# Triple-buffered product PSUM and x staging, single transpose and pair buffers, respaced transpose tasks, and first-row split moved to the vector engine

A Trainium2 kernel in raw Bass, reviewed for correctness before it was run.

## The reference

~~~python
import numpy as np
import jax
import jax.numpy as jnp
def _softmax(x, axis=-1):
    return jax.nn.softmax(x, axis=axis)
def _gelu(x):
    return jax.nn.gelu(x, approximate=True)
def _silu(x):
    return jax.nn.silu(x)
def _sigmoid(x):
    return jax.nn.sigmoid(x)
def _layernorm(x, axis=-1, eps=1e-05):
    m = jnp.mean(x, axis=axis, keepdims=True)
    v = jnp.var(x, axis=axis, keepdims=True)
    return (x - m) / jnp.sqrt(v + eps)
def _scatter_add(tgt, idx, src, axis=0):
    return tgt.at[idx].add(src)
def _segment_sum(src, seg, n):
    return jax.ops.segment_sum(src, seg, n)
kernel_name = 'mk_rec_standalone_d1_rec_r8_e64205'
def setup_inputs(seed: int=0):
    np.random.seed(seed)
    _w = jnp.asarray
    def _rec_inputs():
        import jax
        import jax.numpy as jnp
        _rk = jax.random.key(seed)
        r_inputs = -0.000718957 + 1.00057 * jax.random.normal(jax.random.fold_in(_rk, 1), (2048, 40, 64), jnp.float32)
        return r_inputs
    r_inputs = _rec_inputs()
    def _L0_rec_setup():
        import jax, jax.numpy as jnp
        import numpy as np
        B, N, E = (1024, 40, 64)
        P = N * (N - 1) // 2
        def _pair_indices(n):
            row, col = ([], [])
            for i in range(n - 1):
                for j in range(i + 1, n):
                    row.append(i)
                    col.append(j)
            return (np.asarray(row), np.asarray(col))
        key = jax.random.key(seed)
        k1, k2 = jax.random.split(key)
        inputs = jax.random.normal(k1, (B, N, E), dtype=jnp.float32)
        std = float(np.sqrt(2.0 / (E + E)))
        param = jax.random.normal(k2, (E, P, E), dtype=jnp.float32) * std
        return {'inputs': inputs, 'param': param}
    _L0_rec_all = _L0_rec_setup()
    _L0_rec_in = {k: v for k, v in _L0_rec_all.items() if k in ('param',)}
    del _L0_rec_all
    return {'r_inputs': r_inputs, 'L0_rec_param': _L0_rec_in['param']}
def reference(r_inputs, L0_rec_param):
    import jax
    import jax.numpy as jnp
    def _L0_rec_ref(inputs, param):
        import jax, jax.numpy as jnp
        import numpy as np
        B, N, E = (1024, 40, 64)
        P = N * (N - 1) // 2
        def _pair_indices(n):
            row, col = ([], [])
            for i in range(n - 1):
                for j in range(i + 1, n):
                    row.append(i)
                    col.append(j)
            return (np.asarray(row), np.asarray(col))
        n = inputs.shape[1]
        rowidx, colidx = _pair_indices(n)
        p = inputs[:, rowidx]
        q = inputs[:, colidx]
        out = jnp.einsum('bie,fie,bif->bi', p, param, q)
        return out[:, None, :]
    y = _L0_rec_ref(r_inputs, L0_rec_param)
    return y
_drawn_inputs = setup_inputs
def setup_inputs(seed=0):
    import zlib
    import numpy as np
    out = dict(_drawn_inputs(seed))
    spreads = {}
    factors = {}
    for name, (base, spread) in spreads.items():
        noise = np.random.default_rng([zlib.crc32(name.encode()), seed]).standard_normal(out[name].shape)
        drawn = base * np.exp(spread * noise) if base else spread * noise
        out[name] = jnp.asarray(drawn.astype(out[name].dtype))
    for name, factor in factors.items():
        out[name] = (out[name] * factor).astype(out[name].dtype)
    return out
~~~

## The kernel before

This version passed the check below.

~~~python
from contextlib import ExitStack
import concourse.bass as bass
from concourse import mybir
from concourse.alu_op_type import AluOpType as ALU
F32 = mybir.dt.float32
F32R = mybir.dt.float32r
ACT = mybir.ActivationFunctionType
P = 128
BLK = 8
NJ = BLK // 2
BANK = 512
HALF = 1024
NC = HALF // BANK
LAST = [(2, 6), (3, 7)]
RECT = [(j, d) for j in range(NJ) for d in range(BLK) if (j, d) not in LAST] + LAST
DIAG = [(0, 1), (0, 2), (0, 3), (0, 4), (0, 5), (0, 6), (0, 7), (1, 4), (1, 3), (1, 6), (1, 5), (1, 7),
        (2, 5), (2, 7)] + LAST
def last_use(units, what, value):
    return max([s for s, u in enumerate(units) if u[what] == value], default=-1)
def build(nc, x, w, out):
    B, N, E = x.shape
    NPAIR = w.shape[1]
    assert E * 2 == P and N % BLK == 0 and B % HALF == 0 and NPAIR == N * (N - 1) // 2
    ROWS = N // BLK
    HALVES = B // HALF
    UR, UD = len(RECT), len(DIAG)
    WJ = BLK * 2 * E
    NG = -(-NPAIR // P)
    def pair(n, m):
        return n * (2 * N - n - 1) // 2 + m - n - 1
    def row_of(half, mb):
        return half * ROWS + ROWS - 1 - mb
    def first_block(half, mb):
        return half * ROWS * (ROWS + 1) // 2 + sum(r + 1 for r in range(mb + 1, ROWS))
    def first_unit(half, mb):
        return sum(first_unit_rows(r) for _ in range(half) for r in range(ROWS)) + sum(
            first_unit_rows(r) for r in range(mb + 1, ROWS))
    def first_unit_rows(r):
        return r * UR + UD
    NK = first_block(HALVES, ROWS - 1)
    tasks, slot_tasks = [], {}
    def add_tasks(place, new):
        for i, t in new:
            slot_tasks.setdefault((place, i), []).append(len(tasks))
            tasks.append(t)
    def x_tasks(xb, half):
        return [("x", xb, half, c, j) for c in range(NC) for j in range(NJ)]
    low = {g: min(m // BLK for n in range(N) for m in range(n + 1, N) if pair(n, m) // P == g) for g in range(NG)}
    def done_groups(half, mb):
        return [(g, half) for g in sorted(low, reverse=True) if low[g] == mb]
    diag_groups = {}
    add_tasks("start", [(0, t) for t in x_tasks(ROWS - 1, 0) + x_tasks(ROWS - 2, 0)])
    for half in range(HALVES):
        if half == 0:
            new = [t for xb in range(ROWS - 3, -1, -1) for t in x_tasks(xb, 0)]
            add_tasks(("first", 0), [(1 + i // 2, t) for i, t in enumerate(new)])
        else:
            add_tasks(("first", half), [(1 + i, t) for i, t in enumerate(x_tasks(0, half))])
        for mb in range(ROWS - 1, -1, -1):
            new = x_tasks(mb + 1, half + 1) if mb + 1 < ROWS and half + 1 < HALVES else []
            groups = done_groups(half, mb + 1) if mb + 1 < ROWS else done_groups(half - 1, 0) if half else []
            diag_groups[half, mb] = groups
            assert len(groups) <= 2
            add_tasks(("diag", half, mb), [(i // 2, t) for i, t in enumerate(new)])
            new = [("out", g, h, c, 0) for g, h in groups for c in range(NC)]
            add_tasks(("diag", half, mb), [(NJ + i * NJ // len(new), t) for i, t in enumerate(new)])
    diag_groups["end"] = done_groups(HALVES - 1, 0)
    add_tasks("end", [(0, ("out", g, h, c, 0)) for g, h in diag_groups["end"] for c in range(NC)])
    task_no = {t: i for i, t in enumerate(tasks)}
    out_order = [(t[1], t[2]) for t in tasks if t[0] == "out" and t[3] == 0]
    x_order = [(t[1], t[2]) for t in tasks if t[0] == "x" and t[3:] == (0, 0)]
    def segments(g):
        runs = []
        for n in range(N):
            a, b = max(pair(n, n + 1), g * P), min(pair(n, n + 1) + N - 1 - n, (g + 1) * P)
            if a < b:
                runs.append((a - g * P, n, n + 1 + a - pair(n, n + 1), b - a))
        return runs
    def width(g):
        return min(P, NPAIR - g * P)
    with ExitStack() as ctx:
        def sb(name, shape, dt=F32):
            return ctx.enter_context(nc.sbuf_tensor(name, shape, dt))
        def sem(name):
            return ctx.enter_context(nc.semaphore(name))
        xT = sb("xT", [P, (N // 2) * HALF])
        stack = sb("stack", [P, BLK, HALF], F32R)
        w_raw = sb("w_raw", [P, 2, WJ])
        w_hi = sb("w_hi", [P, NJ, WJ], F32R)
        w_lo = sb("w_lo", [P, NJ, WJ], F32R)
        x_dup = sb("x_dup", [P, 2, HALF])
        x_nat = sb("x_nat", [P, NC, BANK // P, BLK * E])
        prod = sb("prod", [P, 4, HALF])
        o_blk = sb("o_blk", [P, BANK])
        o_pair = sb("o_pair", [P, 2, HALF])
        o_nat = sb("o_nat", [P, HALF // P, P])
        ident = sb("ident", [P, P])
        pick = sb("pick", [P, 64])
        psT = ctx.enter_context(nc.psum_tensor("psT", [P, 2, NC * BANK], F32))
        psO = ctx.enter_context(nc.psum_tensor("psO", [P, BANK], F32))
        psX = ctx.enter_context(nc.psum_tensor("psX", [P, 2, BANK], F32))
        scratch = nc.dram_tensor("scratch", [N, N, B], F32, kind="Internal").ap()
        const_zero = sem("const_zero")
        const_ready = sem("const_ready")
        x_nat_ready = [sem(f"x_nat_ready{c}") for c in range(NC)]
        turned = sem("turned")
        turn_out = sem("turn_out")
        x_dup_ready = [sem(f"x_dup_ready{i}") for i in range(2)]
        stack_hi_ready = sem("stack_hi_ready")
        stack_ready = sem("stack_ready")
        w_raw_ready = [sem(f"w_raw_ready{i}") for i in range(2)]
        w_hi_ready = sem("w_hi_ready")
        w_ready = sem("w_ready")
        t_ready = sem("t_ready")
        prod_ready = sem("prod_ready")
        sums_ready = sem("sums_ready")
        sums_out = sem("sums_out")
        scratch_ready = sem("scratch_ready")
        o_pair_ready = [sem(f"o_pair_ready{i}") for i in range(2)]
        stored = sem("stored")
        def o_pair_loads(o):
            return 16 * sum(len(segments(out_order[i][0])) for i in range(o % 2, o + 1, 2))
        block = ctx.enter_context(nc.Block())
        def rect_blocks(eng, half, mb):
            k, u, start = first_block(half, mb), first_unit(half, mb), 0
            if mb == ROWS - 1:
                yield k, u, mb - 1, True
                start = 1
            if mb - start == 1:
                yield k + start, u + start * UR, mb - 1 - start, False
            elif mb > start:
                with eng.Fori(start, mb) as i:
                    yield k + i, u + i * UR, i * -1 + (mb - 1), False
        @block.tensor
        def _(pe):
            def turn(t):
                kind, a, half, c, j = tasks[t]
                if t >= 2:
                    pe.wait_ge(turn_out, t - 1)
                if kind == "x":
                    if j == 0:
                        pe.wait_ge(x_nat_ready[c], 16 * (x_order.index((a, half)) + 1))
                    for q in range(4):
                        mm = pe.transpose(psX[:, t % 2, q * P:(q + 1) * P], x_nat[:, c, q, j * P:(j + 1) * P], ident[:, :])
                else:
                    o, n = out_order.index((a, half)), width(a)
                    if c == 0:
                        pe.wait_ge(o_pair_ready[o % 2], o_pair_loads(o))
                    for q in range(4):
                        b0 = c * BANK + q * P
                        mm = pe.transpose(psX[:, t % 2, q * n:(q + 1) * n], o_pair[0:n, o % 2, b0:b0 + P], ident[0:n, 0:n])
                mm.then_inc(turned, 1)
            def sum_group(units, first_pos, seen, last):
                for s in (first_pos, first_pos + 1):
                    j, dm = units[s]
                    for c in range(NC):
                        q = 2 * (dm % 2) + c
                        r = 8 * j + dm // 2
                        mm = pe.matmul(psO[32 * q:32 * q + 32, :], pick[:, 32 - r:64 - r],
                                       prod[:, s % 4, c * BANK:(c + 1) * BANK],
                                       start=q not in seen, stop=last and s == first_pos + 1 or last and dm % 2 == 0)
                        seen.add(q)
                if last:
                    mm.then_inc(sums_ready, 1)
            def one_block(units, k, u, place, stack_count, head):
                seen = set()
                for i in range(len(units) // 2):
                    for s in (2 * i, 2 * i + 1):
                        j, dm = units[s]
                        if all(v[0] != j for v in units[:s]):
                            pe.wait_ge(w_ready, k * NJ + (j + 1))
                        if all(v[1] != dm for v in units[:s]):
                            pe.wait_ge(stack_ready, stack_count + dm + 1)
                        if not (head and s < 2):
                            pe.wait_ge(prod_ready, u + (s - 1))
                        for c in range(NC):
                            t = psT[:, s % 2, c * BANK:(c + 1) * BANK]
                            xs = stack[:, dm, c * BANK:(c + 1) * BANK]
                            pe.matmul(t, w_hi[:, j, dm * P:(dm + 1) * P], xs, start=True, stop=False)
                            mm = pe.matmul(t, w_lo[:, j, dm * P:(dm + 1) * P], xs, start=False, stop=True)
                        mm.then_inc(t_ready, 1)
                    if i > 0:
                        if i == 1 and not head:
                            pe.wait_ge(sums_out, k)
                        sum_group(units, 2 * i - 2, seen, False)
                    elif not head:
                        sum_group(RECT, UR - 2, {0, 1, 2, 3}, True)
                    for t in slot_tasks.get((place, i), []):
                        turn(t)
            pe.wait_ge(const_ready, 4)
            for t in slot_tasks["start", 0]:
                turn(t)
            for half in range(HALVES):
                for mb in range(ROWS - 1, -1, -1):
                    count = BLK * row_of(half, mb)
                    for k, u, nb, peeled in rect_blocks(pe, half, mb):
                        one_block(RECT, k, u, ("first", half) if peeled else None, count, peeled and half == 0)
                    one_block(DIAG, first_block(half, mb) + mb, first_unit(half, mb) + mb * UR,
                              ("diag", half, mb), count, False)
            pe.wait_ge(prod_ready, first_unit(HALVES, ROWS - 1))
            sum_group(RECT, UR - 2, {0, 1, 2, 3}, True)
            for t in slot_tasks["end", 0]:
                turn(t)
        @block.vector
        def _(dve):
            dve.memset(ident[:, :], 0.0).then_inc(const_zero, 1)
            dve.memset(pick[:, :], 0.0).then_inc(const_zero, 1)
            dve.wait_ge(const_zero, 2)
            dve.memset(pick[0:64, 32:33], 1.0).then_inc(const_ready, 1)
            dve.memset(pick[64:128, 36:37], 1.0).then_inc(const_ready, 1)
            def one_block(units, u, nb):
                at = [(nb * NJ + j) * HALF for j in range(NJ)]
                if not isinstance(nb, int):
                    at = [dve.snap(a) for a in at]
                for s, (j, dm) in enumerate(units):
                    dve.wait_ge(t_ready, u + (s + 1))
                    dve.tensor_tensor(prod[:, s % 4, :], psT[:, s % 2, :],
                                      xT[:, bass.ds(at[j], HALF)], ALU.mult).then_inc(prod_ready, 1)
            for half in range(HALVES):
                for mb in range(ROWS - 1, -1, -1):
                    for k, u, nb, peeled in rect_blocks(dve, half, mb):
                        xb = ROWS - 2 if peeled else 0
                        dve.wait_ge(turn_out, task_no["x", xb, half, NC - 1, NJ - 1] + 1)
                        one_block(RECT, u, nb)
                    one_block(DIAG, first_unit(half, mb) + mb * UR, mb)
        END = float("inf")
        def stack_pos(dm):
            return max(last_use(DIAG, 1, d) for d in range(dm + 1))
        def follow(units, place, diag, k, more):
            work = []
            if more:
                work += [(last_use(units, 0, j) + 0.6, "w", j) for j in range(NJ)]
                if diag:
                    work += [(stack_pos(dm) + 0.5, "stack", dm) for dm in range(BLK)]
            work += [(2 * i + 1.8, "turn", t) for (p, i), ts in slot_tasks.items() if p == place and p for t in ts]
            work.append((1.7, "sums", 0))
            return sorted(work)
        @block.scalar
        def _(act):
            def split_w(k, u_free, j):
                act.wait_ge(w_raw_ready[j % 2], (k * 2 + (j // 2 + 1)) * 64)
                if u_free is not None:
                    act.wait_ge(t_ready, u_free)
                act.activation(w_hi[:, j, :].rearrange("p (m a e) -> p m a e", a=2, e=E),
                               w_raw[:, j % 2, :].rearrange("p (a m e) -> p m a e", a=2, e=E),
                               ACT.Copy).then_inc(w_hi_ready, 1)
            def split_x(row, u_free, dm):
                act.wait_ge(x_dup_ready[dm % 2], 32 * (BLK // 2 * row + dm // 2 + 1))
                if u_free is not None:
                    act.wait_ge(t_ready, u_free)
                act.activation(stack[:, dm, :], x_dup[:, dm % 2, :], ACT.Copy).then_inc(stack_hi_ready, 1)
            def take_turned(t):
                kind, a, half, c, j = tasks[t]
                if kind == "x":
                    if half > 0:
                        act.wait_ge(prod_ready, first_unit(half - 1, a) + first_unit_rows(a))
                    dst = xT[:, (a * NJ + j) * HALF + c * BANK:(a * NJ + j) * HALF + (c + 1) * BANK]
                    src = psX[:, t % 2, :]
                else:
                    o, n = out_order.index((a, half)), width(a)
                    if o > 0:
                        act.wait_ge(stored, 16 * o)
                    dst = o_nat[:, 4 * c:4 * c + 4, 0:n]
                    src = psX[:, t % 2, 0:4 * n].rearrange("p (q n) -> p q n", n=n)
                act.wait_ge(turned, t + 1)
                act.activation(dst, src, ACT.Copy).then_inc(turn_out, 1)
            def take_sums(k):
                act.wait_ge(sums_ready, k + 1)
                act.wait_ge(scratch_ready, k * 64)
                act.activation(o_blk[:, :], psO[:, :], ACT.Copy).then_inc(sums_out, 1)
            def one_block(units, k, u, place, diag, row, head=False, more=True):
                for pos, what, i in follow(units, place, diag, k, more):
                    if what == "w":
                        split_w(k + 1, u + (last_use(units, 0, i) + 1), i)
                    elif what == "stack":
                        split_x(row + 1, u + (last_use(units, 1, i) + 1), i)
                    elif what == "turn":
                        take_turned(i)
                    elif not head:
                        if place == ("first", 0):
                            raise AssertionError
                        take_sums(k - 1)
            turns = slot_tasks["start", 0]
            for t in turns[:8]:
                take_turned(t)
            split_w(0, None, 0)
            for t in turns[8:]:
                take_turned(t)
            for dm in range(BLK):
                split_x(0, None, dm)
            for j in range(1, NJ):
                split_w(0, None, j)
            for half in range(HALVES):
                for mb in range(ROWS - 1, -1, -1):
                    row = row_of(half, mb)
                    for k, u, nb, peeled in rect_blocks(act, half, mb):
                        one_block(RECT, k, u, ("first", half) if peeled else None, False, row, head=peeled and half == 0)
                    k = first_block(half, mb) + mb
                    one_block(DIAG, k, first_unit(half, mb) + mb * UR, ("diag", half, mb), True, row, more=k + 1 < NK)
            take_sums(NK - 1)
            for t in slot_tasks["end", 0]:
                take_turned(t)
        @block.gpsimd
        def _(pool):
            pool.wait_ge(const_zero, 2)
            pool.affine_select(out=ident[:, :], in_=ident[:, :], compare_op=ALU.not_equal, fill=1.0, base=0,
                               pattern=[[-1, P]], channel_multiplier=1).then_inc(const_ready, 2)
            def split_w(k, j, stacks_before=None):
                pool.wait_ge(w_hi_ready, k * NJ + (j + 1))
                if stacks_before is not None:
                    pool.wait_ge(stack_ready, stacks_before)
                pool.tensor_tensor(w_lo[:, j, :].rearrange("p (m a e) -> p m a e", a=2, e=E),
                                   w_raw[:, j % 2, :].rearrange("p (a m e) -> p m a e", a=2, e=E),
                                   w_hi[:, j, :].bitcast(F32).rearrange("p (m a e) -> p m a e", a=2, e=E),
                                   ALU.subtract).then_inc(w_ready, 1)
            def split_x(row, dm, slots_before=None):
                pool.wait_ge(stack_hi_ready, BLK * row + dm + 1)
                if slots_before is not None:
                    pool.wait_ge(w_ready, slots_before)
                pool.tensor_tensor(stack[64:128, dm, :], x_dup[64:128, dm % 2, :], stack[64:128, dm, :].bitcast(F32),
                                   ALU.subtract).then_inc(stack_ready, 1)
            def diag_block(k, row):
                before, slots = "w", k * NJ + NJ
                for pos, what, i in follow(DIAG, None, True, k, True):
                    if what == "w":
                        split_w(k + 1, i, BLK * (row + 1) + stacks if before == "stack" else None)
                        slots += 1
                    elif what == "stack":
                        split_x(row + 1, i, slots if before == "w" else None)
                        stacks = i + 1
                    else:
                        continue
                    before = what
            split_w(0, 0)
            for dm in range(BLK):
                split_x(0, dm, 1 if dm == 0 else None)
            for j in range(1, NJ):
                split_w(0, j, BLK if j == 1 else None)
            for half in range(HALVES):
                for mb in range(ROWS - 1, -1, -1):
                    for k, u, nb, peeled in rect_blocks(pool, half, mb):
                        for j in range(NJ):
                            split_w(k + 1, j)
                    k = first_block(half, mb) + mb
                    if k + 1 < NK:
                        diag_block(k, row_of(half, mb))
        @block.sync
        def _(sp):
            blocks = [(half, mb, nb) for half in range(HALVES) for mb in range(ROWS - 1, -1, -1)
                      for nb in list(range(mb - 1, -1, -1)) + [mb]]
            def load_w(k, j):
                half, mb, nb = blocks[k]
                if 4 * k + j >= 2:
                    sp.wait_ge(w_ready, 4 * k + j - 1)
                d0 = 2 * j + 1 if nb == mb else 0
                for a in range(2):
                    i = pair(BLK * nb + 2 * j + a, BLK * mb + d0)
                    for r in range(2):
                        sp.dma_start(w_raw[64 * r:64 * r + 64, j % 2, (a * BLK + d0) * E:(a + 1) * BLK * E],
                                     w[:, i:i + BLK - d0, :].rearrange("f i e -> f (i e)")).then_inc(w_raw_ready[j % 2], 16)
            def load_x(xb, half, c):
                o = x_order.index((xb, half))
                if o > 0:
                    pxb, ph = x_order[o - 1]
                    sp.wait_ge(turned, task_no["x", pxb, ph, c, NJ - 1] + 1)
                b0 = half * HALF + c * BANK
                sp.dma_start(x_nat[:, c, :, :],
                             x[b0:b0 + BANK, BLK * xb:BLK * xb + BLK, :].rearrange("(t p) n e -> p t (n e)", p=P)
                             ).then_inc(x_nat_ready[c], 16)
            def dup_x(row, dm):
                half, mb = row // ROWS, ROWS - 1 - row % ROWS
                if BLK * row + dm >= 2:
                    sp.wait_ge(stack_ready, BLK * row + dm - 1)
                if dm == 0:
                    sp.wait_ge(turn_out, task_no["x", mb, half, NC - 1, NJ - 1] + 1)
                a = dm % 2
                col = (NJ * mb + dm // 2) * HALF
                for r in range(2):
                    sp.dma_start(x_dup[64 * r:64 * r + 64, dm % 2, :],
                                 xT[64 * a:64 * a + 64, col:col + HALF]).then_inc(x_dup_ready[dm % 2], 16)
            def write_sums(k):
                half, mb, nb = blocks[k]
                sp.wait_ge(sums_out, k + 1)
                for q in range(4):
                    a, c = q // 2, q % 2
                    b0 = half * HALF + c * BANK
                    dst = scratch[BLK * nb:BLK * nb + BLK, BLK * mb:BLK * mb + BLK, b0:b0 + BANK]
                    sp.dma_start(dst.rearrange("n (d a) b -> n d a b", a=2)[:, :, a, :],
                                 o_blk[32 * q:32 * q + 32, :]).then_inc(scratch_ready, 16)
            def load_pairs(o, k_last):
                g, half = out_order[o]
                sp.wait_ge(scratch_ready, 64 * (k_last + 1))
                if o >= 2:
                    pg, ph = out_order[o - 2]
                    sp.wait_ge(turned, task_no["out", pg, ph, NC - 1, 0] + 1)
                for p0, n, m, cnt in segments(g):
                    sp.dma_start(o_pair[p0:p0 + cnt, o % 2, :],
                                 scratch[n, m:m + cnt, half * HALF:(half + 1) * HALF]).then_inc(o_pair_ready[o % 2], 16)
            def store(o):
                g, half = out_order[o]
                sp.wait_ge(turn_out, task_no["out", g, half, NC - 1, 0] + 1)
                sp.dma_start(out[half * HALF:(half + 1) * HALF, 0, P * g:P * g + width(g)].rearrange("(t p) i -> p t i", p=P),
                             o_nat[:, :, 0:width(g)]).then_inc(stored, 16)
            load_x(ROWS - 1, 0, 0)
            load_x(ROWS - 1, 0, 1)
            load_w(0, 0)
            load_w(0, 1)
            load_x(ROWS - 2, 0, 0)
            load_x(ROWS - 2, 0, 1)
            xs = iter(x_order[2:])
            dup_x(0, 0)
            dup_x(0, 1)
            for dm in range(2, BLK):
                dup_x(0, dm)
            load_w(0, 2)
            load_w(0, 3)
            for k, (half, mb, nb) in enumerate(blocks):
                diag, peeled = nb == mb, k == first_block(half, ROWS - 1)
                units = DIAG if diag else RECT
                place = ("diag", half, mb) if diag else ("first", half) if peeled else None
                row = row_of(half, mb)
                work = []
                if k + 1 < NK:
                    work += [(-3, "w", 0), (-3, "w", 1)]
                    work += [(last_use(units, 0, j) + 0.65, "w", j + 2) for j in range(2)]
                    if diag:
                        work += [(-2, "dup", 0), (-2, "dup", 1)]
                        work += [(stack_pos(dm) + 0.55, "dup", dm + 2) for dm in range(BLK - 2)]
                if k > 0:
                    work.append((1.75, "sums", k - 1))
                for (p, i), ts in slot_tasks.items():
                    if p == place and p:
                        for t in ts:
                            kind, g, h, c, j = tasks[t]
                            if kind == "out" and c == 1:
                                o = out_order.index((g, h))
                                early = -0.5 if mb > 0 else 1.76
                                work.append((early, "pairs", o))
                                work.append((2 * i + 1.9, "store", o))
                if nb == max(mb - 1, 0) and not diag or mb == 0:
                    if mb + 1 < ROWS and half + 1 < HALVES:
                        work += [(-1, "x", (mb + 1, half + 1, c)) for c in range(NC)]
                if diag and mb == 0 and half + 1 < HALVES:
                    work += [(50, "x", (0, half + 1, c)) for c in range(NC)]
                if k == 0:
                    for xb in range(ROWS - 3, -1, -1):
                        for c in range(NC):
                            before = task_no["x", xb + 1, 0, c, NJ - 1]
                            at = next((i for (p, i), ts in slot_tasks.items() if p == place and before in ts), -1)
                            work.append((2 * at + 1.95, "x", (xb, 0, c)))
                for pos, what, i in sorted(work, key=lambda v: v[0]):
                    if what == "w":
                        load_w(k + 1, i)
                    elif what == "dup":
                        dup_x(row + 1, i)
                    elif what == "sums":
                        write_sums(i)
                    elif what == "pairs":
                        load_pairs(i, k - 2 if pos < 1.75 else k - 1)
                    elif what == "store":
                        store(i)
                    else:
                        load_x(*i)
            write_sums(NK - 1)
            for g, h in diag_groups["end"]:
                load_pairs(out_order.index((g, h)), NK - 1)
            for g, h in diag_groups["end"]:
                store(out_order.index((g, h)))
            sp.wait_ge(stored, 16 * len(out_order))
def kernel(r_inputs, L0_rec_param):
    import numpy as np
    import concourse.bacc as bacc
    from concourse.bass_utils import run_bass_kernel_spmd
    nc = bacc.Bacc("TRN2", target_bir_lowering=False, num_devices=1)
    x = np.ascontiguousarray(r_inputs)
    w = np.ascontiguousarray(L0_rec_param)
    x_ap = nc.dram_tensor("x", x.shape, F32, kind="ExternalInput").ap()
    w_ap = nc.dram_tensor("w", w.shape, F32, kind="ExternalInput").ap()
    out_ap = nc.dram_tensor("out", (x.shape[0], 1, w.shape[1]), F32, kind="ExternalOutput").ap()
    build(nc, x_ap, w_ap, out_ap)
    r = run_bass_kernel_spmd(nc, [{"x": x, "w": w}], core_ids=[0])
    return r.results[0]["out"]
~~~

## The change

The author wants the tensor engine to run further ahead of the vector engine by giving the unit products three two-bank PSUM slots instead of two. The two banks are one from cutting the transpose buffer to one bank, with the initial transposes borrowing the still idle product banks, and the one bank that was unused before. The x staging buffer grows to three slots and is prefetched one block earlier, paid for by a single output-pair buffer. Transposes are spread to at most one per unit, and the vector engine takes the first row's low-part subtraction so that startup no longer queues behind GpSimd.

~~~diff
--- before.py
+++ after.py
@@ -24,8 +24,9 @@
     ROWS = N // BLK
     HALVES = B // HALF
     UR, UD = len(RECT), len(DIAG)
     WJ = BLK * 2 * E
+    ND = 3
     NG = -(-NPAIR // P)
     def pair(n, m):
         return n * (2 * N - n - 1) // 2 + m - n - 1
     def row_of(half, mb):
@@ -52,19 +53,18 @@
     add_tasks("start", [(0, t) for t in x_tasks(ROWS - 1, 0) + x_tasks(ROWS - 2, 0)])
     for half in range(HALVES):
         if half == 0:
             new = [t for xb in range(ROWS - 3, -1, -1) for t in x_tasks(xb, 0)]
-            add_tasks(("first", 0), [(1 + i // 2, t) for i, t in enumerate(new)])
+            add_tasks(("first", 0), [(2 + i, t) for i, t in enumerate(new)])
         else:
-            add_tasks(("first", half), [(1 + i, t) for i, t in enumerate(x_tasks(0, half))])
+            add_tasks(("first", half), [(2 * i + 3, t) for i, t in enumerate(x_tasks(0, half))])
         for mb in range(ROWS - 1, -1, -1):
             new = x_tasks(mb + 1, half + 1) if mb + 1 < ROWS and half + 1 < HALVES else []
             groups = done_groups(half, mb + 1) if mb + 1 < ROWS else done_groups(half - 1, 0) if half else []
             diag_groups[half, mb] = groups
-            assert len(groups) <= 2
-            add_tasks(("diag", half, mb), [(i // 2, t) for i, t in enumerate(new)])
+            add_tasks(("diag", half, mb), [(i + 1, t) for i, t in enumerate(new)])
             new = [("out", g, h, c, 0) for g, h in groups for c in range(NC)]
-            add_tasks(("diag", half, mb), [(NJ + i * NJ // len(new), t) for i, t in enumerate(new)])
+            add_tasks(("diag", half, mb), [(10 + i, t) for i, t in enumerate(new)])
     diag_groups["end"] = done_groups(HALVES - 1, 0)
     add_tasks("end", [(0, ("out", g, h, c, 0)) for g, h in diag_groups["end"] for c in range(NC)])
     task_no = {t: i for i, t in enumerate(tasks)}
     out_order = [(t[1], t[2]) for t in tasks if t[0] == "out" and t[3] == 0]
@@ -87,26 +87,31 @@
         stack = sb("stack", [P, BLK, HALF], F32R)
         w_raw = sb("w_raw", [P, 2, WJ])
         w_hi = sb("w_hi", [P, NJ, WJ], F32R)
         w_lo = sb("w_lo", [P, NJ, WJ], F32R)
-        x_dup = sb("x_dup", [P, 2, HALF])
+        x_dup = sb("x_dup", [P, ND, HALF])
         x_nat = sb("x_nat", [P, NC, BANK // P, BLK * E])
         prod = sb("prod", [P, 4, HALF])
         o_blk = sb("o_blk", [P, BANK])
-        o_pair = sb("o_pair", [P, 2, HALF])
+        o_pair = sb("o_pair", [P, HALF])
         o_nat = sb("o_nat", [P, HALF // P, P])
         ident = sb("ident", [P, P])
         pick = sb("pick", [P, 64])
-        psT = ctx.enter_context(nc.psum_tensor("psT", [P, 2, NC * BANK], F32))
+        psT = ctx.enter_context(nc.psum_tensor("psT", [P, 3, NC * BANK], F32))
         psO = ctx.enter_context(nc.psum_tensor("psO", [P, BANK], F32))
-        psX = ctx.enter_context(nc.psum_tensor("psX", [P, 2, BANK], F32))
+        psX = ctx.enter_context(nc.psum_tensor("psX", [P, BANK], F32))
+        N_START = len(slot_tasks["start", 0])
+        def turn_bank(t):
+            return psT[:, t % 6 // 2, t % 2 * BANK:(t % 2 + 1) * BANK] if t < N_START else psX[:, :]
+        def turn_before(t):
+            return t - 6 if t < N_START else t - 1 if t > N_START else -1
         scratch = nc.dram_tensor("scratch", [N, N, B], F32, kind="Internal").ap()
         const_zero = sem("const_zero")
         const_ready = sem("const_ready")
         x_nat_ready = [sem(f"x_nat_ready{c}") for c in range(NC)]
         turned = sem("turned")
         turn_out = sem("turn_out")
-        x_dup_ready = [sem(f"x_dup_ready{i}") for i in range(2)]
+        x_dup_ready = [sem(f"x_dup_ready{i}") for i in range(ND)]
         stack_hi_ready = sem("stack_hi_ready")
         stack_ready = sem("stack_ready")
         w_raw_ready = [sem(f"w_raw_ready{i}") for i in range(2)]
         w_hi_ready = sem("w_hi_ready")
@@ -115,12 +120,12 @@
         prod_ready = sem("prod_ready")
         sums_ready = sem("sums_ready")
         sums_out = sem("sums_out")
         scratch_ready = sem("scratch_ready")
-        o_pair_ready = [sem(f"o_pair_ready{i}") for i in range(2)]
+        o_pair_ready = sem("o_pair_ready")
         stored = sem("stored")
         def o_pair_loads(o):
-            return 16 * sum(len(segments(out_order[i][0])) for i in range(o % 2, o + 1, 2))
+            return 16 * sum(len(segments(out_order[i][0])) for i in range(o + 1))
         block = ctx.enter_context(nc.Block())
         def rect_blocks(eng, half, mb):
             k, u, start = first_block(half, mb), first_unit(half, mb), 0
             if mb == ROWS - 1:
@@ -130,26 +135,31 @@
                 yield k + start, u + start * UR, mb - 1 - start, False
             elif mb > start:
                 with eng.Fori(start, mb) as i:
                     yield k + i, u + i * UR, i * -1 + (mb - 1), False
+        rect_slots = [s % 3 for s in range(UR)]
+        diag_slots = {True: [(s + 2) % 3 for s in range(UD)], False: [s % 3 for s in range(UD)]}
+        def tail(slots):
+            return {v: max(s for s in range(len(slots)) if slots[s] == v) - len(slots) for v in range(3)}
+        either_tail = {v: max(tail(rect_slots)[v], tail(diag_slots[True])[v]) for v in range(3)}
         @block.tensor
         def _(pe):
             def turn(t):
                 kind, a, half, c, j = tasks[t]
-                if t >= 2:
-                    pe.wait_ge(turn_out, t - 1)
+                if turn_before(t) >= 0:
+                    pe.wait_ge(turn_out, turn_before(t) + 1)
                 if kind == "x":
                     if j == 0:
                         pe.wait_ge(x_nat_ready[c], 16 * (x_order.index((a, half)) + 1))
                     for q in range(4):
-                        mm = pe.transpose(psX[:, t % 2, q * P:(q + 1) * P], x_nat[:, c, q, j * P:(j + 1) * P], ident[:, :])
+                        mm = pe.transpose(turn_bank(t)[:, q * P:(q + 1) * P], x_nat[:, c, q, j * P:(j + 1) * P], ident[:, :])
                 else:
                     o, n = out_order.index((a, half)), width(a)
                     if c == 0:
-                        pe.wait_ge(o_pair_ready[o % 2], o_pair_loads(o))
+                        pe.wait_ge(o_pair_ready, o_pair_loads(o))
                     for q in range(4):
                         b0 = c * BANK + q * P
-                        mm = pe.transpose(psX[:, t % 2, q * n:(q + 1) * n], o_pair[0:n, o % 2, b0:b0 + P], ident[0:n, 0:n])
+                        mm = pe.transpose(turn_bank(t)[:, q * n:(q + 1) * n], o_pair[0:n, b0:b0 + P], ident[0:n, 0:n])
                 mm.then_inc(turned, 1)
             def sum_group(units, first_pos, seen, last):
                 for s in (first_pos, first_pos + 1):
                     j, dm = units[s]
@@ -161,43 +171,51 @@
                                        start=q not in seen, stop=last and s == first_pos + 1 or last and dm % 2 == 0)
                         seen.add(q)
                 if last:
                     mm.then_inc(sums_ready, 1)
-            def one_block(units, k, u, place, stack_count, head):
+            def one_block(units, k, u, slots, before, place, stack_count, head):
                 seen = set()
-                for i in range(len(units) // 2):
-                    for s in (2 * i, 2 * i + 1):
-                        j, dm = units[s]
-                        if all(v[0] != j for v in units[:s]):
-                            pe.wait_ge(w_ready, k * NJ + (j + 1))
-                        if all(v[1] != dm for v in units[:s]):
-                            pe.wait_ge(stack_ready, stack_count + dm + 1)
-                        if not (head and s < 2):
+                for s, (j, dm) in enumerate(units):
+                    if all(v[0] != j for v in units[:s]):
+                        pe.wait_ge(w_ready, k * NJ + (j + 1))
+                    if all(v[1] != dm for v in units[:s]):
+                        pe.wait_ge(stack_ready, stack_count + dm + 1)
+                    last = max([v for v in range(s) if slots[v] == slots[s]], default=None)
+                    if last is None and before is not None:
+                        last = before[slots[s]]
+                    if last is not None:
+                        pe.wait_ge(prod_ready, u + (last + 1))
+                    elif s < 3:
+                        pe.wait_ge(turn_out, N_START)
+                    for c in range(NC):
+                        t = psT[:, slots[s], c * BANK:(c + 1) * BANK]
+                        xs = stack[:, dm, c * BANK:(c + 1) * BANK]
+                        pe.matmul(t, w_hi[:, j, dm * P:(dm + 1) * P], xs, start=True, stop=False)
+                        mm = pe.matmul(t, w_lo[:, j, dm * P:(dm + 1) * P], xs, start=False, stop=True)
+                    mm.then_inc(t_ready, 1)
+                    if s % 2 == 1:
+                        if s > 1:
                             pe.wait_ge(prod_ready, u + (s - 1))
-                        for c in range(NC):
-                            t = psT[:, s % 2, c * BANK:(c + 1) * BANK]
-                            xs = stack[:, dm, c * BANK:(c + 1) * BANK]
-                            pe.matmul(t, w_hi[:, j, dm * P:(dm + 1) * P], xs, start=True, stop=False)
-                            mm = pe.matmul(t, w_lo[:, j, dm * P:(dm + 1) * P], xs, start=False, stop=True)
-                        mm.then_inc(t_ready, 1)
-                    if i > 0:
-                        if i == 1 and not head:
-                            pe.wait_ge(sums_out, k)
-                        sum_group(units, 2 * i - 2, seen, False)
-                    elif not head:
-                        sum_group(RECT, UR - 2, {0, 1, 2, 3}, True)
-                    for t in slot_tasks.get((place, i), []):
+                            if s == 3 and not head:
+                                pe.wait_ge(sums_out, k)
+                            sum_group(units, s - 3, seen, False)
+                        elif not head:
+                            pe.wait_ge(prod_ready, u)
+                            sum_group(RECT, UR - 2, {0, 1, 2, 3}, True)
+                    for t in slot_tasks.get((place, s), []):
                         turn(t)
             pe.wait_ge(const_ready, 4)
             for t in slot_tasks["start", 0]:
                 turn(t)
             for half in range(HALVES):
                 for mb in range(ROWS - 1, -1, -1):
                     count = BLK * row_of(half, mb)
                     for k, u, nb, peeled in rect_blocks(pe, half, mb):
-                        one_block(RECT, k, u, ("first", half) if peeled else None, count, peeled and half == 0)
-                    one_block(DIAG, first_block(half, mb) + mb, first_unit(half, mb) + mb * UR,
-                              ("diag", half, mb), count, False)
+                        head = peeled and half == 0
+                        before = None if head else tail(diag_slots[False]) if peeled else either_tail
+                        one_block(RECT, k, u, rect_slots, before, ("first", half) if peeled else None, count, head)
+                    one_block(DIAG, first_block(half, mb) + mb, first_unit(half, mb) + mb * UR, diag_slots[mb > 0],
+                              tail(rect_slots if mb > 0 else diag_slots[True]), ("diag", half, mb), count, False)
             pe.wait_ge(prod_ready, first_unit(HALVES, ROWS - 1))
             sum_group(RECT, UR - 2, {0, 1, 2, 3}, True)
             for t in slot_tasks["end", 0]:
                 turn(t)
@@ -207,33 +225,37 @@
             dve.memset(pick[:, :], 0.0).then_inc(const_zero, 1)
             dve.wait_ge(const_zero, 2)
             dve.memset(pick[0:64, 32:33], 1.0).then_inc(const_ready, 1)
             dve.memset(pick[64:128, 36:37], 1.0).then_inc(const_ready, 1)
-            def one_block(units, u, nb):
+            def one_block(units, slots, u, nb):
                 at = [(nb * NJ + j) * HALF for j in range(NJ)]
                 if not isinstance(nb, int):
                     at = [dve.snap(a) for a in at]
                 for s, (j, dm) in enumerate(units):
                     dve.wait_ge(t_ready, u + (s + 1))
-                    dve.tensor_tensor(prod[:, s % 4, :], psT[:, s % 2, :],
+                    dve.tensor_tensor(prod[:, s % 4, :], psT[:, slots[s], :],
                                       xT[:, bass.ds(at[j], HALF)], ALU.mult).then_inc(prod_ready, 1)
+            for dm in range(BLK):
+                dve.wait_ge(stack_hi_ready, dm + 1)
+                dve.tensor_tensor(stack[64:128, dm, :], x_dup[64:128, dm % ND, :], stack[64:128, dm, :].bitcast(F32),
+                                  ALU.subtract).then_inc(stack_ready, 1)
             for half in range(HALVES):
                 for mb in range(ROWS - 1, -1, -1):
                     for k, u, nb, peeled in rect_blocks(dve, half, mb):
                         xb = ROWS - 2 if peeled else 0
                         dve.wait_ge(turn_out, task_no["x", xb, half, NC - 1, NJ - 1] + 1)
-                        one_block(RECT, u, nb)
-                    one_block(DIAG, first_unit(half, mb) + mb * UR, mb)
+                        one_block(RECT, rect_slots, u, nb)
+                    one_block(DIAG, diag_slots[mb > 0], first_unit(half, mb) + mb * UR, mb)
         END = float("inf")
         def stack_pos(dm):
-            return max(last_use(DIAG, 1, d) for d in range(dm + 1))
+            return max([last_use(DIAG, 1, d) for d in range(dm + 1)] + [2 * dm - 2])
         def follow(units, place, diag, k, more):
             work = []
             if more:
                 work += [(last_use(units, 0, j) + 0.6, "w", j) for j in range(NJ)]
                 if diag:
                     work += [(stack_pos(dm) + 0.5, "stack", dm) for dm in range(BLK)]
-            work += [(2 * i + 1.8, "turn", t) for (p, i), ts in slot_tasks.items() if p == place and p for t in ts]
+            work += [(i + 0.8, "turn", t) for (p, i), ts in slot_tasks.items() if p == place and p for t in ts]
             work.append((1.7, "sums", 0))
             return sorted(work)
         @block.scalar
         def _(act):
@@ -244,25 +266,26 @@
                 act.activation(w_hi[:, j, :].rearrange("p (m a e) -> p m a e", a=2, e=E),
                                w_raw[:, j % 2, :].rearrange("p (a m e) -> p m a e", a=2, e=E),
                                ACT.Copy).then_inc(w_hi_ready, 1)
             def split_x(row, u_free, dm):
-                act.wait_ge(x_dup_ready[dm % 2], 32 * (BLK // 2 * row + dm // 2 + 1))
+                i = BLK * row + dm
+                act.wait_ge(x_dup_ready[i % ND], 32 * (i // ND + 1))
                 if u_free is not None:
                     act.wait_ge(t_ready, u_free)
-                act.activation(stack[:, dm, :], x_dup[:, dm % 2, :], ACT.Copy).then_inc(stack_hi_ready, 1)
+                act.activation(stack[:, dm, :], x_dup[:, i % ND, :], ACT.Copy).then_inc(stack_hi_ready, 1)
             def take_turned(t):
                 kind, a, half, c, j = tasks[t]
                 if kind == "x":
                     if half > 0:
                         act.wait_ge(prod_ready, first_unit(half - 1, a) + first_unit_rows(a))
                     dst = xT[:, (a * NJ + j) * HALF + c * BANK:(a * NJ + j) * HALF + (c + 1) * BANK]
-                    src = psX[:, t % 2, :]
+                    src = turn_bank(t)
                 else:
                     o, n = out_order.index((a, half)), width(a)
                     if o > 0:
                         act.wait_ge(stored, 16 * o)
                     dst = o_nat[:, 4 * c:4 * c + 4, 0:n]
-                    src = psX[:, t % 2, 0:4 * n].rearrange("p (q n) -> p q n", n=n)
+                    src = turn_bank(t)[:, 0:4 * n].rearrange("p (q n) -> p q n", n=n)
                 act.wait_ge(turned, t + 1)
                 act.activation(dst, src, ACT.Copy).then_inc(turn_out, 1)
             def take_sums(k):
                 act.wait_ge(sums_ready, k + 1)
@@ -316,9 +339,9 @@
             def split_x(row, dm, slots_before=None):
                 pool.wait_ge(stack_hi_ready, BLK * row + dm + 1)
                 if slots_before is not None:
                     pool.wait_ge(w_ready, slots_before)
-                pool.tensor_tensor(stack[64:128, dm, :], x_dup[64:128, dm % 2, :], stack[64:128, dm, :].bitcast(F32),
+                pool.tensor_tensor(stack[64:128, dm, :], x_dup[64:128, (BLK * row + dm) % ND, :], stack[64:128, dm, :].bitcast(F32),
                                    ALU.subtract).then_inc(stack_ready, 1)
             def diag_block(k, row):
                 before, slots = "w", k * NJ + NJ
                 for pos, what, i in follow(DIAG, None, True, k, True):
@@ -330,13 +353,10 @@
                         stacks = i + 1
                     else:
                         continue
                     before = what
-            split_w(0, 0)
-            for dm in range(BLK):
-                split_x(0, dm, 1 if dm == 0 else None)
-            for j in range(1, NJ):
-                split_w(0, j, BLK if j == 1 else None)
+            for j in range(NJ):
+                split_w(0, j)
             for half in range(HALVES):
                 for mb in range(ROWS - 1, -1, -1):
                     for k, u, nb, peeled in rect_blocks(pool, half, mb):
                         for j in range(NJ):
@@ -368,17 +388,18 @@
                              x[b0:b0 + BANK, BLK * xb:BLK * xb + BLK, :].rearrange("(t p) n e -> p t (n e)", p=P)
                              ).then_inc(x_nat_ready[c], 16)
             def dup_x(row, dm):
                 half, mb = row // ROWS, ROWS - 1 - row % ROWS
-                if BLK * row + dm >= 2:
-                    sp.wait_ge(stack_ready, BLK * row + dm - 1)
+                i = BLK * row + dm
+                if i >= ND:
+                    sp.wait_ge(stack_ready, i - ND + 1)
                 if dm == 0:
                     sp.wait_ge(turn_out, task_no["x", mb, half, NC - 1, NJ - 1] + 1)
                 a = dm % 2
                 col = (NJ * mb + dm // 2) * HALF
                 for r in range(2):
-                    sp.dma_start(x_dup[64 * r:64 * r + 64, dm % 2, :],
-                                 xT[64 * a:64 * a + 64, col:col + HALF]).then_inc(x_dup_ready[dm % 2], 16)
+                    sp.dma_start(x_dup[64 * r:64 * r + 64, i % ND, :],
+                                 xT[64 * a:64 * a + 64, col:col + HALF]).then_inc(x_dup_ready[i % ND], 16)
             def write_sums(k):
                 half, mb, nb = blocks[k]
                 sp.wait_ge(sums_out, k + 1)
                 for q in range(4):
@@ -389,14 +410,14 @@
                                  o_blk[32 * q:32 * q + 32, :]).then_inc(scratch_ready, 16)
             def load_pairs(o, k_last):
                 g, half = out_order[o]
                 sp.wait_ge(scratch_ready, 64 * (k_last + 1))
-                if o >= 2:
-                    pg, ph = out_order[o - 2]
+                if o >= 1:
+                    pg, ph = out_order[o - 1]
                     sp.wait_ge(turned, task_no["out", pg, ph, NC - 1, 0] + 1)
                 for p0, n, m, cnt in segments(g):
-                    sp.dma_start(o_pair[p0:p0 + cnt, o % 2, :],
-                                 scratch[n, m:m + cnt, half * HALF:(half + 1) * HALF]).then_inc(o_pair_ready[o % 2], 16)
+                    sp.dma_start(o_pair[p0:p0 + cnt, :],
+                                 scratch[n, m:m + cnt, half * HALF:(half + 1) * HALF]).then_inc(o_pair_ready, 16)
             def store(o):
                 g, half = out_order[o]
                 sp.wait_ge(turn_out, task_no["out", g, half, NC - 1, 0] + 1)
                 sp.dma_start(out[half * HALF:(half + 1) * HALF, 0, P * g:P * g + width(g)].rearrange("(t p) i -> p t i", p=P),
@@ -405,12 +426,11 @@
             load_x(ROWS - 1, 0, 1)
             load_w(0, 0)
             load_w(0, 1)
             load_x(ROWS - 2, 0, 0)
-            load_x(ROWS - 2, 0, 1)
-            xs = iter(x_order[2:])
             dup_x(0, 0)
             dup_x(0, 1)
+            load_x(ROWS - 2, 0, 1)
             for dm in range(2, BLK):
                 dup_x(0, dm)
             load_w(0, 2)
             load_w(0, 3)
@@ -423,10 +443,11 @@
                 if k + 1 < NK:
                     work += [(-3, "w", 0), (-3, "w", 1)]
                     work += [(last_use(units, 0, j) + 0.65, "w", j + 2) for j in range(2)]
                     if diag:
-                        work += [(-2, "dup", 0), (-2, "dup", 1)]
-                        work += [(stack_pos(dm) + 0.55, "dup", dm + 2) for dm in range(BLK - 2)]
+                        work += [(stack_pos(dm) + 0.55, "dup", dm + ND) for dm in range(BLK - ND)]
+                    if nb == 0:
+                        work += [(-2, "dup", dm) for dm in range(ND)]
                 if k > 0:
                     work.append((1.75, "sums", k - 1))
                 for (p, i), ts in slot_tasks.items():
                     if p == place and p:
@@ -434,21 +455,23 @@
                             kind, g, h, c, j = tasks[t]
                             if kind == "out" and c == 1:
                                 o = out_order.index((g, h))
                                 early = -0.5 if mb > 0 else 1.76
+                                if diag_groups[half, mb].index((g, h)) > 0:
+                                    early = i - 1.1
                                 work.append((early, "pairs", o))
-                                work.append((2 * i + 1.9, "store", o))
-                if nb == max(mb - 1, 0) and not diag or mb == 0:
-                    if mb + 1 < ROWS and half + 1 < HALVES:
-                        work += [(-1, "x", (mb + 1, half + 1, c)) for c in range(NC)]
-                if diag and mb == 0 and half + 1 < HALVES:
-                    work += [(50, "x", (0, half + 1, c)) for c in range(NC)]
+                                work.append((i + 0.9, "store", o))
+                if half + 1 < HALVES:
+                    if k == first_block(half, ROWS - 1) + 1:
+                        work += [(-1, "x", (ROWS - 1, half + 1, c)) for c in range(NC)]
+                    if diag and mb < ROWS - 1:
+                        work += [(NJ * (c + 1) + 0.9, "x", (mb, half + 1, c)) for c in range(NC)]
                 if k == 0:
                     for xb in range(ROWS - 3, -1, -1):
                         for c in range(NC):
                             before = task_no["x", xb + 1, 0, c, NJ - 1]
                             at = next((i for (p, i), ts in slot_tasks.items() if p == place and before in ts), -1)
-                            work.append((2 * at + 1.95, "x", (xb, 0, c)))
+                            work.append((at + 0.9, "x", (xb, 0, c)))
                 for pos, what, i in sorted(work, key=lambda v: v[0]):
                     if what == "w":
                         load_w(k + 1, i)
                     elif what == "dup":
~~~

## The check

The check is the build for the chip, then a run in the instruction-level simulator with its race detector on. The run must end, and the outputs must be finite and agree with the reference within bounds. The ways it can end:

A. it passes
B. a data race: two accesses to the same memory (SBUF, PSUM or DRAM) that nothing orders, a PSUM bank conflict among them
C. a semaphore race: a wait that different increments can meet, or an increment or clear that is not ordered with a wait and can change what the wait sees
D. deadlock or hang: instructions wait on each other for ever, whether the build finds the cycle, the simulator stops, or the run times out
E. NaN or inf turns up in an output or on the way
F. wrong values: finite, but they differ from the reference by more than the check allows
G. a read of memory that was never written or still holds another tile's data, or an access out of bounds
H. the build refuses the kernel: no space, an operand or instruction that the hardware rules do not allow, or a check of the builder such as low-precision accumulation
I. the chip stops the program with an error

## The review, before the run

**Space.** PSUM is psT 3×2 banks, psO 1 and psX 1, which is 8 of 8. In SBUF, `x_dup` gains 4 KiB per partition and `o_pair` loses 4 KiB. The total stays at 211,712 bytes, as in the version that passed.

**psT slots (least trusted place).** RECT has 32 units, so the slot sequence does not close over a block.
- `tail(rect_slots)` is {0:-2, 1:-1, 2:-3}. `tail(diag_slots[True])` is {0:-3, 1:-2, 2:-1}. `tail(diag_slots[False])` is {0:-1, 1:-3, 2:-2}.
- A looped RECT may follow a RECT or a DIAG, and `either_tail` is the per-slot maximum, so it is conservative.
- The peeled RECT of half 1 follows the mb=0 DIAG and uses the False tail. The mb=0 DIAG follows the mb=1 DIAG and uses the True tail.
- The vector engine uses the same `slots[s]`, and `pe.wait_ge(prod_ready, u + (last + 1))` covers every overwrite.

**Startup banks.** Tasks 0–15 use six psT banks, with a wait on task t-6. Units 0–2 of the head block wait for `turn_out` ≥ 16. Task 16 is the first to touch psX. Later tasks wait for t-1, so the single bank is safe.

**prod ring.** At odd s the wait `u + (s - 1)` covers units s-3 and s-2, which are then summed. Unit v+4 rewrites the slot only after its own `t_ready`, which follows that sum in tensor-engine order. At s=1 `pe.wait_ge(prod_ready, u)` covers the previous block's last pair. Both 32 and 16 are multiples of 4.

**x_dup ring.** SP, ACT, GpSimd and the vector engine's row 0 all use i%3 with i = 8·row+dm. Ready counts are 32·(i//3+1). Reuse waits for `stack_ready` ≥ i-2, which is exactly the split of i-3. The prefetch at `nb == 0` needs at most 8·(row+1) splits, all finished or running in the preceding block.

**stack_ready from two engines.** The vector engine makes the first 8 increments. The first GpSimd increment follows ACT's wait on `t_ready`, which follows the tensor engine's wait for 8, so the two sets are ordered. Both inputs of the vector subtract start at partition 64, so they share a quadrant.

**Startup order.** `load_x(3,0,1)` now follows `dup_x(0,1)`, which needs only `turn_out` ≥ 8. It precedes `dup_x(0,3)`, the first that needs a split. ACT's tasks 8–15 therefore get their data before anything waits on the splits. No cycle.

**DIAG order.** ACT runs stack at -0.5, 0.5, 2.5, 8.5, 8.5, 12.5, 14.5, 15.5; w at 6.6, 11.6, 14.6, 15.6; turns at 1.8–8.8 and from 10.8. SP's dup 3–7 at -0.45, 0.55, 2.55, 8.55, 8.55 each follow the split they wait for. Its x loads at 4.9 and 8.9 follow turns 4 and 8. Everything each wait needs is earlier in the order.

**Output pairs.** Group lows are 0,0,1,1,2,3,4, so a DIAG has at most two groups and slots 10–13 fit in 16 units. The second load at 11.9 ties with the first store at 11.9, and the stable sort runs the store first. It waits only for the turn at s=11, and the load then feeds s=12. ACT's `stored` wait at 12.8 is met by that store.

At the end, the second load waits for `turned` of the first group, which depends on no later store. The first store follows and frees `o_nat`. No deadlock.

**x_nat and xT in half 1.** The load of (mb,1) in DIAG(0,mb) follows the turns of (mb+1,1), matching `x_order`. xT overwrites still wait for the end of that row in `prod_ready`. `dup_x` waits for the last turn of its block.

**Head block.** The 24 turns sit at s=2–25. The loads at -0.1, 5.9, 9.9, 13.9 and 17.9 each come before the turns that need them, at 2, 10, 14, 18 and 22.

**Scratch.** `k_last` is k-2 only where at least one RECT separates the rows, or for the previous half. The other loads sit after the 1.75 write.

**Numerics.** The split arithmetic, matmuls and selector sums are unchanged. Only the engine that subtracts row 0 differs.

Chances: A 86%, B 4%, C 2%, D 4%, E 0.5%, F 1.5%, G 0.5%, H 1%, I 0.5%.

Forecast: A.

## The result

The version passed the check.

## Which parts matter

Each of these was run through the same check:

- the change without its part at lines 144 to 211 (from `mm = pe.transpose(psX[:, t % 2, q * P:(q + 1) * P], x_nat[:, c, q, j *`) of the kernel before: was refused by the build ("IndexError: too many indices for AP: access pattern is 2-dimensional, but 3 were indexed /   line 495, in kernel: build(nc, x_ap, w_ap, out_ap) /   line 144, in build: @block.tensor")

## Why

The run passed. The orderings below are read from the code. The one leave-out run decides little, and every slip named here is not run.

**Product slots in psT.** Three slots do not divide 32 units, so slot order does not close over a block.
- A RECT ends with units 29, 30, 31 in slots 2, 0, 1. A DIAG with `mb > 0` starts at slot 2 and ends with slots 0, 1, 2. The DIAG at `mb == 0` ends with slot 0.
- The tensor engine turns this into `pe.wait_ge(prod_ready, u + (last + 1))`, and the vector engine reads `psT[:, slots[s], :]` from the same lists.
- For a looped RECT, `either_tail` gives -2 for slot 0 and -1 for slot 1. After another RECT these are exactly the last users; after a DIAG they are one unit stricter than needed.
- Slip: the DIAG tail alone would make unit 0 wait for `u - 2`. Unit -2, which may still be being read in slot 0, would be overwritten.
- Slip: `either_tail` for the peeled RECT of the second half would wait for `u - 1`, although the preceding DIAG's last unit also sits in slot 0.

From unit 2 on, `pe.wait_ge(prod_ready, u)` at s = 1 already covers the preceding block.

**Borrowed banks.** The 16 start tasks cycle through six psT banks, and from task 6 on each waits for task t-6. The head block's first three units wait with `pe.wait_ge(turn_out, N_START)`. From task 17 on, each psX use waits for the task just before it. The old distance of two on one bank would let a transpose overwrite data that ACT still reads.

**x_dup ring.** Eight pieces per row do not divide by three, so the running index `i = BLK * row + dm` selects slot, semaphore and count. Reuse waits for `sp.wait_ge(stack_ready, i - ND + 1)`, the split of piece i-3. With `dm % ND` as the slot, piece 8 would take slot 0, last held by piece 6, while the wait covers only pieces 0 to 5. The vector engine's `dm % ND` is right because it serves row 0 only.

**One counter, two producers.** `stack_ready` gets its first eight increments from the vector engine and the rest from GpSimd. GpSimd's first needs ACT's split, which waits on `t_ready` for units that themselves needed all eight.

**Start-up order.** SP issues `load_x(ROWS - 2, 0, 1)` before the loop over `dup_x`. Piece 3 waits for a split. That split follows ACT's sixteenth turn, which needs this load. Placed after the loop, the load would close a cycle.

**o_pair.** Its reload waits for `turned` of group o-1. With the old o-2, a load could overwrite pairs not yet transposed. `o_pair_ready` is compared with the total of all loads so far, and no later load can be in flight at that point.

**The leave-out run.** Without the part at lines 144 to 211, the build stops with "IndexError: too many indices for AP: access pattern is 2-dimensional, but 3 were indexed". The old `psX[:, t % 2, ...]` indexing no longer fits the one-bank psX. This shows that the pieces are tied by shape. It tests no wait or slot choice.

The evidence does not settle whether each wait is necessary, or whether the change saves any time.

## On a chip

The skill's PSUM page says the chip does not arbitrate when two engines touch the same bank and quadrant at the same time. The waits traced above must therefore also hold under real engine timing, which no run here shows. Speed on a chip, and the accuracy there of the float32r high/low split, rest on nothing shown.

## The review in hindsight

The forecast was right. The deciding step was working out the tails as numbers, {0:-2, 1:-1, 2:-3} for RECT and the two DIAG variants, and matching them against the blocks that can precede the looped RECT, the peeled RECT and the last DIAG. The DIAG with `mb > 0`, which follows a RECT and uses its tail, got no line, but it holds by the same numbers.

The start-up paragraph was also well grounded. It found that `load_x(ROWS - 2, 0, 1)` stands before the first `dup_x` that needs a split, which is the condition that avoids a cycle.

Three places were treated thinly. The second half's peeled block, whose turns now sit at `2 * i + 3`, was not traced slot by slot: eight tasks land at s = 3 to 17, inside 32 units. The `sums_out` wait, now written at `s == 3`, got no line of its own; it still precedes the first sum of the block's own units, while the sum at s = 1 finishes the preceding block's group in psO. The review also did not notice that the s = 1 wait on `prod_ready` makes the tails matter only for units 0 and 1, which would have narrowed the riskiest check. None of these changes the outcome.

## What to carry to other kernels

When a ring's depth changes, check whether the new depth divides the number of items per block. If it does not, compute the last user of each slot across every possible block boundary, and check that all engines use the same index.
When a buffer shrinks to one copy, re-derive each reuse wait from distance two to distance one.
When loads are reordered on one in-order queue, follow each wait on that queue back through the other engines to see whether it needs a load that is still behind it.
